# A change to a kernel

A Trainium2 kernel in Tile for eight cores. Each change is traced through the code before it is run; then its result is given, and at the end why.

## The reference

~~~python
import numpy as np
import jax
import jax.numpy as jnp
def _softmax(x, axis=-1):
    return jax.nn.softmax(x, axis=axis)
def _gelu(x):
    return jax.nn.gelu(x, approximate=True)
def _silu(x):
    return jax.nn.silu(x)
def _sigmoid(x):
    return jax.nn.sigmoid(x)
def _layernorm(x, axis=-1, eps=1e-5):
    m = jnp.mean(x, axis=axis, keepdims=True)
    v = jnp.var(x, axis=axis, keepdims=True)
    return (x - m) / jnp.sqrt(v + eps)
def _scatter_add(tgt, idx, src, axis=0):
    return tgt.at[idx].add(src)
def _segment_sum(src, seg, n):
    return jax.ops.segment_sum(src, seg, n)
kernel_name = 'mk_conv_preact_d2_conv_nchw8_71512b'
def setup_float32(seed: int = 0):
    np.random.seed(seed)
    _w = jnp.asarray
    def _rec_inputs():
        import jax
        import jax.numpy as jnp
        _gk = jax.random.key(0)
        x = -9.629e-05 + 1 * jax.random.normal(jax.random.fold_in(_gk, 1), (8, 8, 1024, 1024), jnp.float32)
        return x
    x = _rec_inputs()
    def _L0_conv_setup():
        import jax, jax.numpy as jnp
        import numpy as np
        import math
        B, C_IN, C_OUT = (32, 8, 8)
        H, W = (1024, 1024)
        KH, KW = (3, 3)
        STRIDE = 1
        PAD = 1
        key = jax.random.key(0)
        k1, k2, k3 = jax.random.split(key, 3)
        stdv = math.sqrt(1.0 / (C_IN * KH * KW))
        x = jax.random.normal(k1, (B, C_IN, H, W), dtype=jnp.float32)
        weight = jax.random.uniform(k2, (C_OUT, C_IN, KH, KW), dtype=jnp.float32, minval=-stdv, maxval=stdv)
        bias = jax.random.uniform(k3, (C_OUT,), dtype=jnp.float32, minval=-stdv, maxval=stdv)
        return {'input': x, 'weight': weight, 'bias': bias}
    _L0_conv_all = _L0_conv_setup()
    _L0_conv_in = {k: v for k, v in _L0_conv_all.items() if k in ('weight', 'bias', )}
    del _L0_conv_all
    def _L1_conv_setup():
        import jax, jax.numpy as jnp
        import numpy as np
        key = jax.random.key(0)
        k1, k2, k3 = jax.random.split(key, 3)
        x = jax.random.normal(k1, (16, 8, 1024, 1024), dtype=jnp.float32)
        weight = jax.random.normal(k2, (8, 8, 3, 3), dtype=jnp.float32) * 0.1
        bias = jax.random.normal(k3, (8,), dtype=jnp.float32) * 0.1
        return {'x': x, 'weight': weight, 'bias': bias}
    _L1_conv_all = _L1_conv_setup()
    _L1_conv_in = {k: v for k, v in _L1_conv_all.items() if k in ('weight', 'bias', )}
    del _L1_conv_all
    return {
        "x": x,
        "L0_conv_weight": _L0_conv_in["weight"],
        "L0_conv_bias": _L0_conv_in["bias"],
        "L1_conv_weight": _L1_conv_in["weight"],
        "L1_conv_bias": _L1_conv_in["bias"],
    }
def reference_float32(x, L0_conv_weight, L0_conv_bias, L1_conv_weight, L1_conv_bias):
    import jax
    import jax.numpy as jnp
    def _L0_conv_ref(input, weight, bias):
        import jax, jax.numpy as jnp
        import numpy as np
        import math
        B, C_IN, C_OUT = (32, 8, 8)
        H, W = (1024, 1024)
        KH, KW = (3, 3)
        STRIDE = 1
        PAD = 1
        out = jax.lax.conv_general_dilated(input, weight, window_strides=(STRIDE, STRIDE), padding=[(PAD, PAD), (PAD, PAD)], dimension_numbers=('NCHW', 'OIHW', 'NCHW'))
        return out + bias[None, :, None, None]
    def _L1_conv_ref(x, weight, bias):
        import jax, jax.numpy as jnp
        import numpy as np
        out = jax.lax.conv_general_dilated(x, weight, window_strides=(1, 1), padding=((1, 1), (1, 1)), dimension_numbers=('NCHW', 'OIHW', 'NCHW'))
        return out + bias[None, :, None, None]
    def _gn(v, G=4, eps=1e-5):
        B_, C_, H_, W_ = v.shape
        g = v.reshape(B_, G, C_ // G, H_, W_)
        m = jnp.mean(g, axis=(2, 3, 4), keepdims=True)
        s = jnp.var(g, axis=(2, 3, 4), keepdims=True)
        return ((g - m) / jnp.sqrt(s + eps)).reshape(v.shape)
    def _ln_c(v, eps=1e-6):
        m = jnp.mean(v, axis=1, keepdims=True)
        s = jnp.var(v, axis=1, keepdims=True)
        return (v - m) / jnp.sqrt(s + eps)
    def _ln_t(v, eps=1e-5):
        m = jnp.mean(v, axis=-1, keepdims=True)
        s = jnp.var(v, axis=-1, keepdims=True)
        return (v - m) / jnp.sqrt(s + eps)
    def _to_tokens(v):
        B_, C_, H_, W_ = v.shape
        return v.reshape(B_, C_, H_ * W_).transpose(0, 2, 1)
    def _from_tokens(t, like):
        B_, C_, H_, W_ = like.shape
        return t.transpose(0, 2, 1).reshape(B_, C_, H_, W_)
    x = x + _L0_conv_ref(_gn(x), L0_conv_weight, L0_conv_bias)
    x = x + _L1_conv_ref(_gn(x), L1_conv_weight, L1_conv_bias)
    return x
_drawn_inputs = setup_float32
def setup_float32(seed=0):
    import zlib
    import numpy as np
    out = dict(_drawn_inputs(seed))
    spreads = {}
    factors = {}
    for name, (base, spread) in spreads.items():
        noise = np.random.default_rng([zlib.crc32(name.encode()), seed]).standard_normal(out[name].shape)
        drawn = base * np.exp(spread * noise) if base else spread * noise
        out[name] = jnp.asarray(drawn.astype(out[name].dtype))
    for name, factor in factors.items():
        out[name] = (out[name] * factor).astype(out[name].dtype)
    return out
def setup_inputs():
    return {k: jnp.asarray(v).astype(jnp.bfloat16) for k, v in setup_float32(0).items()}
def reference(**inputs):
    out = reference_float32(**{k: v.astype(jnp.float32) for k, v in inputs.items()})
    return jax.tree.map(lambda v: v.astype(jnp.bfloat16), out)
~~~

## The kernel

This version passes the check below.

~~~python
import numpy as np
import concourse.bass as bass
from concourse import mybir
from concourse.expressions import smax, smin
from concourse.libnrt import PhysicalAddress, get_dma_mask_from_physical, logical_to_physical_core_id
BF = mybir.dt.bfloat16
F32 = mybir.dt.float32
A = mybir.ActivationFunctionType
ALU = mybir.AluOpType
ET = mybir.EngineType
AX = mybir.AxisListType
NIMG = 8
C = 1024
CP = 1026
RING = 6
NORM = float(2 * 1024 * 1024)
PHYS = [[logical_to_physical_core_id(lg, nid, trn_type="TRN2") for lg in range(128)] for nid in range(2)]
GROUPS = [list(range(8))]
class Geo:
    def __init__(self, rows, nb, col):
        self.rows, self.nb, self.col = rows, nb, col
        self.off = 136 if rows == 146 else 116
        self.own = 8 if rows == 146 else 4
        self.order = list(range(1, nb - 1)) + [0, nb - 1]
        ng = rows // 16
        self.groups = []
        for g in [*range(1, ng), 0]:
            self.groups.append((16 * g, 16, self.pieces(16 * g, 16)))
        if rows % 16:
            self.groups.append((16 * ng, 4, self.pieces(16 * ng, 4)))
        else:
            self.groups.append(self.groups.pop(ng - 2))
        pos = {b: k for k, b in enumerate(self.order)}
        self.ready = [max(pos[b] for b, *_ in ps) for _, _, ps in self.groups]
    def pieces(self, r0, n):
        out, r = [], r0
        while r < r0 + n:
            last = r >= 12 * (self.nb - 1)
            b = self.nb - 1 if last else r // 12
            j = r - self.off if last else r % 12
            k = min(12 - j, r0 + n - r)
            out.append((b, j, k, r - r0))
            r += k
        return out
G8 = Geo(128, 11, 24)
G7 = Geo(146, 13, 0)
ACTPOS = (1, 3, 6, 8)
def geo(i):
    return G8 if i < 2 else G7
def input_shard_spec():
    return {}
def _tables():
    p = np.arange(128)
    row, ch = p // 8, p % 8
    grp = ch // 2
    onehot = (grp[:, None] == np.arange(4)[None, :]).astype(np.float32)
    core = np.zeros((8, 128, 56), np.float32)
    def own(idx, lo, up):
        j = row - idx
        return ((j >= lo) & (j < up)).astype(np.float32)[:, None] * onehot
    for pid in range(8):
        for g, w, last in ((G7, pid - 1, 6), (G8, pid, 7)):
            o = g.col
            m = np.ones((128, 4), np.float32)
            if w == 0:
                m[row < 2, 0] = 0
                m[row < 1, 2] = 0
            if w == last:
                m[row >= 14, 1] = 0
                m[row == 13, 3] = 0
            core[pid, :, o:o + 4] = m
            core[pid, :, o + 4:o + 8] = 1 - m
            if w < 0:
                continue
            hi = 12 if g is G8 or w == last else 10
            core[pid, :, o + 8:o + 12] = own(2, 0, 12) * ((g.nb - 1) * 1024 / NORM)
            core[pid, :, o + 12:o + 16] = own(2, g.own, hi) * (1024 / NORM)
            core[pid, :, o + 16:o + 20] = own(1, 0, 12) / NORM
            core[pid, :, o + 20:o + 24] = own(1, g.own, hi) / NORM
        core[pid, :, 48:52] = own(2, 0, 12) / NORM
        core[pid, :, 52:56] = own(2, 0, 12) * ((G8.nb - 1 - len(ACTPOS)) * 1024 / NORM)
    mask = np.zeros((128, 3, 14), np.float32)
    ident = np.zeros((128, 3, 112), np.float32)
    for kh in range(3):
        for o in range(14):
            mask[row - o == kh, kh, o] = 1
    for o in range(14):
        for c in range(8):
            ident[(row == o + 1) & (ch == c), 1, o * 8 + c] = 1
    shared = np.concatenate([mask.reshape(128, -1), ident.reshape(128, -1)], 1)
    sel = np.zeros((4, 128), np.float32)
    sel[grp, p] = 1
    rep = np.zeros((8, 128), np.float32)
    rep[ch, p] = 1
    return core, shared, sel, rep
def kernel(tc, ins, outs):
    nc = tc.nc
    x, out = ins["x"], outs[0]
    core_np, shared_np, sel_np, rep_np = _tables()
    bf = np.dtype(mybir.dt.np(BF))
    d_core = nc.inline_tensor(core_np, name="d_core")
    d_shared = nc.inline_tensor(shared_np.astype(bf), name="d_shared")
    d_sel = nc.inline_tensor(sel_np, name="d_sel")
    d_rep = nc.inline_tensor(rep_np.astype(bf), name="d_rep")
    pid = nc.sync.partition_id()
    base7 = nc.sync.snap(smax(pid - 1, 0) * 146)
    base8 = nc.sync.snap(pid * 128)
    from contextlib import ExitStack
    with ExitStack() as es:
        pool = es.enter_context(tc.sbuf_pool(name="big", bufs=1))
        small = es.enter_context(tc.sbuf_pool(name="small", bufs=2))
        psum = es.enter_context(tc.psum_pool(name="psum", bufs=3))
        psmall = es.enter_context(tc.psum_pool(name="psmall", bufs=2))
        es.enter_context(tc.manual_schedule(engines={ET.Pool, ET.SP, ET.PE, ET.Activation, ET.DVE}))
        X = [pool.tile([128, 13, CP], BF, name=f"x{q}") for q in range(2)]
        Y = [pool.tile([112, 13, CP], BF, name=f"y{q}") for q in range(2)]
        L = [pool.tile([128, 7, CP], BF, name=f"land{q}") for q in range(RING)]
        core = pool.tile([128, 56], F32, name="core")
        shared = pool.tile([128, 42 + 336], BF, name="shared")
        sel = pool.tile([4, 128], F32, name="sel")
        rep = pool.tile([8, 128], BF, name="rep")
        wc = [pool.tile([8, 73], BF, name=f"wc{q}") for q in range(2)]
        T = [pool.tile([128, 3, 112], BF, name="T0"), pool.tile([128, 3, 96], BF, name="T1")]
        rs_ = [pool.tile([128, 73], F32, name=f"rs{q}") for q in range(2)]
        eps = pool.tile([128, 1], F32, name="eps")
        junk = pool.tile([128, C], BF, name="junk")
        junk2 = pool.tile([128, C], BF, name="junk2")
        zero = pool.tile([128, 512], BF, name="zero")
        recv = [pool.tile([4, 8, 2], F32, name=f"recv{q}") for q in range(2)]
        dummy = pool.tile([128, 1], F32, name="dummy")
        nc.vector.memset(eps[:], 1e-5)
        nc.vector.memset(zero[:], 0.0)
        for q in range(2):
            nc.gpsimd.memset(X[q][:, G8.nb:13, :], 0.0)
        nc.scalar.dma_start(out=shared[:], in_=d_shared[:])
        nc.scalar.dma_start(out=rep[:], in_=d_rep[:])
        for q, nm in enumerate(("L0", "L1")):
            with nc.allow_non_contiguous_dma(reason="tiny weights"):
                nc.scalar.dma_start(out=wc[q][:, 0:72].rearrange("i (k o) -> i k o", o=8), in_=ins[f"{nm}_conv_weight"][:].rearrange("o i kh kw -> i (kh kw) o"))
                nc.scalar.dma_start(out=wc[q][:, 72:73], in_=ins[f"{nm}_conv_bias"][:].unsqueeze(1))
        nc.scalar.dma_start(out=core[:], in_=d_core[bass.ds(nc.scalar.partition_id(), 1)].rearrange("a p f -> (a p) f"))
        nc.scalar.dma_start(out=sel[:], in_=d_sel[:])
        nc.scalar.activation(dummy[:], eps[:], A.Sqrt)
        def load(i):
            g = geo(i)
            base = base8 if g is G8 else base7
            xt = X[i % 2]
            xv = x[i].rearrange("c r w -> r c w")
            def go():
                for b in g.order:
                    if b == 0:
                        nc.sync.dma_start(out=xt[16:128, 0, 1:1025], in_=xv[bass.ds(base, 14)])
                        nc.sync.dma_start(out=xt[0:16, 0, 1:1025], in_=xv[bass.ds(smax(base - 2, 0), 2)])
                    elif b == g.nb - 1:
                        nc.sync.dma_start(out=xt[0:112, b, 1:1025], in_=xv[bass.ds(base + (g.off - 2), 14)])
                        nc.sync.dma_start(out=xt[112:128, b, 1:1025], in_=xv[bass.ds(smin(base + (g.off + 12), 1022), 2)])
                    else:
                        nc.sync.dma_start(out=xt[:, b, 1:1025], in_=xv[bass.ds(base + (12 * b - 2), 16)])
            if i < 2:
                go()
            else:
                with tc.If(pid > 0):
                    go()
        load(0)
        load(1)
        masks = shared[:, 0:42].rearrange("p (k o) -> p k o", k=3)
        ident = shared[:, 42:378].rearrange("p (k m) -> p k m", k=3)
        def warm(n):
            ps = psum.tile([128, C], F32, name="ps", tag="conv")
            for _ in range(n):
                nc.tensor.matmul(ps[:, 0:512], lhsT=zero[:, 0:128], rhs=zero[:], start=True, stop=True)
        def spread(q):
            r = psmall.tile([128, 128], F32, name="r", tag="ps")
            nc.tensor.matmul(r[:, 0:73], lhsT=rep[:], rhs=wc[q][:], start=True, stop=True)
            nc.scalar.activation(rs_[q][:], r[:, 0:73], A.Identity)
        def build(q):
            no = 14 if q == 0 else 12
            t = T[q][:].rearrange("p k (o c) -> p k o c", c=8)
            tmp = small.tile([128, 3, no * 8], BF, name="tmp", tag="tmp", bufs=1)
            tv = tmp[:].rearrange("p k (o c) -> p k o c", c=8)
            for kh in range(3):
                mb = masks[:, kh, 0:no].unsqueeze(2).to_broadcast([128, no, 8])
                for kw in range(3):
                    rb = rs_[q][:, kh * 24 + kw * 8:kh * 24 + kw * 8 + 8].unsqueeze(1).to_broadcast([128, no, 8])
                    nc.gpsimd.tensor_tensor((t if kh == 0 else tv)[:, kw], mb, rb, ALU.mult)
                if kh:
                    nc.gpsimd.tensor_tensor(T[q][:], T[q][:], tmp[:], ALU.add)
        def bn_new():
            return small.tile([128, 13, 2, 6], F32, name="bn", tag="bn", bufs=2)
        def bn_block(i, bn, b):
            for h in range(2):
                nc.vector.bn_stats(bn[:, b, h, :], X[i % 2][:, b, 1 + 512 * h:513 + 512 * h])
        def bn_end(i, bn):
            nb = geo(i).nb
            ag = small.tile([128, 2, 2], F32, name="ag", tag="ag")
            nc.vector.bn_aggr(ag[:, 0, :], bn[:, 0:nb - 1].rearrange("p a b s -> p (a b s)"))
            nc.vector.bn_aggr(ag[:, 1, :], bn[:, nb - 1].rearrange("p b s -> p (b s)"))
            sq = small.tile([128, 2], F32, name="sq", tag="sq")
            nc.vector.tensor_tensor(sq[:], ag[:, :, 0], ag[:, :, 0], ALU.mult)
            nc.vector.tensor_tensor(ag[:, :, 1], ag[:, :, 1], sq[:], ALU.add)
            o = geo(i).col
            return [(ag[:, 0, :], o + 8), (ag[:, 1, :], o + 12)]
        nx = [0]
        def exchange(parts):
            pr = psmall.tile([128, 128], F32, name="pr", tag="ps")
            mine = small.tile([4, 2], F32, name="mine", tag="mine")
            k = parts[0][0].shape[0]
            for j, (ap, o) in enumerate(parts):
                nc.tensor.matmul(pr[0:4, 0:2], lhsT=core[0:k, o:o + 4], rhs=ap, start=j == 0, stop=j == len(parts) - 1)
            nc.vector.tensor_copy(mine[:], pr[0:4, 0:2])
            return send_stats(mine)
        def exchange_y(i, acc):
            g = geo(i)
            nb = g.nb
            pr = psmall.tile([128, 128], F32, name="pr", tag="ps")
            mine = small.tile([4, 2], F32, name="mine", tag="mine")
            prv = pr[0:4, 0:2 * nb].rearrange("p (b s) -> p b s", s=2)
            nc.tensor.matmul(prv[:, 0:nb - 1], lhsT=core[0:112, g.col + 16:g.col + 20], rhs=acc[:, 0:nb - 1, :], start=True, stop=True)
            nc.tensor.matmul(prv[:, nb - 1], lhsT=core[0:112, g.col + 20:g.col + 24], rhs=acc[:, nb - 1, :], start=True, stop=True)
            nc.vector.tensor_reduce(out=mine[:], in_=prv.rearrange("p b s -> p s b"), axis=AX.X, op=ALU.add)
            return send_stats(mine)
        def send_stats(mine):
            rv = recv[nx[0] % 2]
            nx[0] += 1
            with tc.collective(replica_groups=GROUPS, shared_outs=[rv[:]], sems=1, stream="st") as cc:
                inc = cc.remote_dma_broadcast_einops(rv[:], mine[:], remote_sem=cc.sems[0], repeat="R p f -> S p R f")
                cc.wait_inc(cc.sems[0], inc, acquire=[rv[:]])
            return rv
        def prep(i, rv, q):
            g = geo(i)
            kk, mm = (128, 112) if q == 0 else (112, 96)
            pb = psmall.tile([128, 128], F32, name="pb", tag="ps")
            nc.tensor.matmul(pb[:, 0:16], lhsT=sel[:], rhs=rv[:].rearrange("p r s -> p (r s)"), start=True, stop=True)
            dst = (X if q == 0 else Y)[i % 2]
            st = small.tile([128, 8], F32, name="st", tag="st", bufs=4)
            nc.vector.tensor_reduce(out=st[:, 0:2], in_=pb[:, 0:16].rearrange("p (r s) -> p s r", s=2), axis=AX.X, op=ALU.add)
            nc.vector.scalar_tensor_tensor(out=st[:, 2:3], in0=st[:, 0:1], scalar=st[:, 0:1], in1=st[:, 1:2], op0=ALU.mult, op1=ALU.subtract)
            nc.vector.tensor_scalar(st[:, 2:3], st[:, 2:3], -1.0, 0.0, ALU.mult, ALU.max)
            nc.scalar.activation(st[:, 3:4], st[:, 2:3], A.Sqrt, bias=eps[:])
            hl = small.tile([128, 2], BF, name="hl", tag="hl", bufs=4)
            nc.vector.tensor_copy(hl[:, 0:1], st[:, 0:1])
            nc.vector.tensor_copy(dst[0:kk, 0:g.nb, 0:CP:CP - 1], hl[0:kk, 0:1].unsqueeze(2).to_broadcast([kk, g.nb, 2]))
            nc.vector.tensor_tensor(hl[:, 1:2], st[:, 0:1], hl[:, 0:1], ALU.subtract)
            nc.vector.reciprocal(st[:, 4:5], st[:, 3:4])
            w = small.tile([128, 3, 112], BF, name="w", tag="w", bufs=4)
            for kw in range(3):
                nc.vector.scalar_tensor_tensor(out=w[0:kk, kw, 0:mm], in0=T[q][0:kk, kw], scalar=st[0:kk, 4:5], in1=ident[0:kk, kw, 0:mm], op0=ALU.mult, op1=ALU.add)
            nc.vector.tensor_tensor(st[:, 5:6], rs_[q][:, 72:73], st[:, 0:1], ALU.add)
            nc.vector.tensor_scalar(st[:, 6:8], core[:, g.col + 4 + 2 * q:g.col + 6 + 2 * q], hl[:, 0:1], None, ALU.mult)
            return dict(i=i, q=q, w=w, st=st, hl=hl, pb=pb, c=None)
        def prep_tail(P):
            i, q, w, st, hl, pb = P["i"], P["q"], P["w"], P["st"], P["hl"], P["pb"]
            g = geo(i)
            kk, mm = (128, 112) if q == 0 else (112, 96)
            dst = (X if q == 0 else Y)[i % 2]
            for j in range(6):
                kw, s = j // 2, j % 2
                nc.tensor.matmul(pb[0:mm, 32:33], lhsT=w[0:kk, kw, 0:mm], rhs=hl[0:kk, s:s + 1], start=j == 0, stop=j == 5)
            c = small.tile([112, 1], F32, name="c", tag="c", bufs=4)
            nc.vector.tensor_tensor(c[0:mm], st[0:mm, 5:6], pb[0:mm, 32:33], ALU.subtract)
            lo, up = (0, 16) if q == 0 else (0, 8)
            l = g.nb - 1
            m = g.col + 2 * q
            nc.vector.tensor_scalar(dst[lo:up, 0, :], dst[lo:up, 0, :], core[lo:up, m:m + 1], st[lo:up, 6:7], ALU.mult, ALU.add)
            nc.vector.tensor_scalar(dst[96:kk, l, :], dst[96:kk, l, :], core[96:kk, m + 1:m + 2], st[96:kk, 7:8], ALU.mult, ALU.add)
            P["c"] = c
        def conv(P, b):
            i, q, w = P["i"], P["q"], P["w"]
            src = (X if q == 0 else Y)[i % 2]
            kk, mm = (128, 112) if q == 0 else (112, 96)
            ps = psum.tile([128, C], F32, name="ps", tag="conv")
            for kw in range(3):
                for h in range(2):
                    nc.tensor.matmul(ps[0:mm, h * 512:h * 512 + 512], lhsT=w[0:kk, kw, 0:mm], rhs=src[0:kk, b, h * 512 + kw:h * 512 + kw + 512], start=kw == 0, stop=kw == 2)
            if P["c"] is None:
                prep_tail(P)
            return ps
        def c0blk(P, acc, b):
            ps = conv(P, b)
            yb = Y[P["i"] % 2][:, b, 1:1025]
            nc.scalar.activation(yb, ps[0:112], A.Identity, bias=P["c"][:], accum_out=acc[:, b, 0:1])
            nc.vector.scalar_tensor_tensor(out=junk[0:112], in0=yb, scalar=1.0, in1=yb, op0=ALU.mult, op1=ALU.mult, accum_out=acc[:, b, 1:2])
        def c1blk(P, b):
            ps = conv(P, b)
            nc.scalar.activation(Y[P["i"] % 2][0:96, b, 1:1025], ps[0:96], A.Identity, bias=P["c"][0:96])
        ns = [0]
        def step(i, grp, split=False):
            g = geo(i)
            r0, n, pieces = grp
            k = ns[0]
            ns[0] += 1
            land = L[k % RING]
            yt = Y[i % 2]
            with tc.collective(replica_groups=GROUPS, shared_outs=[land[:]], sems=2, stream=f"s{k % 4}") as cc:
                for arm in tc.SwitchCoreId([ET.Pool], n=256):
                    ph = PHYS[arm.node_id_4 & 1]
                    r = arm.logical % 8
                    root = arm.logical - r
                    tgt = PhysicalAddress.from_phys(ph[root])
                    if r == 0:
                        cc.wait_entry_barrier(synchronizes=[land[:]])
                        for q, (a, z) in enumerate(((0, 3), (3, 7))):
                            inc = sum(bin(get_dma_mask_from_physical(ph[root + s + 1], ph[root])).count("1") for s in range(a, z))
                            cc.wait_inc(cc.sems[q], inc, acquire=[land[:, a:z]])
                    else:
                        m = get_dma_mask_from_physical(arm.pa.phys, tgt.phys)
                        sem = cc.sems[0 if r <= 3 else 1].sem
                        pcs = [([yt[8 * j:8 * (j + c), b]], [bass.Dst(land[8 * d:8 * (d + c), r - 1], rid=tgt.rid, pnc=tgt.pnc, write_sem=sem)]) for b, j, c, d in pieces]
                        cc.remote_dma_fused([bass.RemoteDMATransfer(dma_engine_mask=m, pieces=pcs)])
            ov = out[i].rearrange("c r w -> r c w")
            def store(s):
                first = (s + 1 if g is G8 else s) * g.rows + r0
                rows = n if n == 16 or s == 6 else 2
                nc.sync.dma_start(out=ov[first:first + rows], in_=land[0:8 * rows, s, 1:1025])
            def local():
                if g is G8:
                    for b, j, c, d in pieces:
                        nc.sync.dma_start(out=ov[r0 + d:r0 + d + c], in_=yt[8 * j:8 * (j + c), b, 1:1025])
            with tc.If(pid == 0):
                local()
                for s in range(3 if split else 7):
                    store(s)
            if split:
                with tc.If(pid == 0):
                    for s in range(3, 7):
                        store(s)
        spread(0)
        warm(16)
        spread(1)
        bn = bn_new()
        accx = small.tile([128, 2, len(ACTPOS)], F32, name="accx", tag="accx", bufs=1)
        g = geo(0)
        for k, b in enumerate(g.order):
            if k in ACTPOS:
                j = ACTPOS.index(k)
                xb = X[0][:, b, 1:1025]
                nc.scalar.activation(junk2[:], xb, A.Identity, accum_out=accx[:, 0, j:j + 1])
                nc.scalar.activation(junk2[:], xb, A.Square, accum_out=accx[:, 1, j:j + 1])
            else:
                bn_block(0, bn, b)
        build(0)
        warm(12)
        ag = small.tile([128, 3, 2], F32, name="ag0", tag="ag0", bufs=1)
        bnp = small.tile([128, G8.nb, 12], F32, name="bnp", tag="bnp", bufs=1)
        dv = [b for k, b in enumerate(g.order[:-1]) if k not in ACTPOS]
        for j, b in enumerate(dv):
            nc.gpsimd.tensor_copy(bnp[:, j, :], bn[:, b].rearrange("p h s -> p (h s)"))
        nc.vector.tensor_reduce(out=ag[:, 2, :], in_=accx[:], axis=AX.X, op=ALU.add)
        nc.vector.bn_aggr(ag[:, 0, :], bnp[:, 0:len(dv)].rearrange("p a s -> p (a s)"))
        nc.vector.bn_aggr(ag[:, 1, :], bn[:, g.nb - 1].rearrange("p b s -> p (b s)"))
        sq = small.tile([128, 2], F32, name="sq", tag="sq")
        nc.vector.tensor_tensor(sq[:], ag[:, 0:2, 0], ag[:, 0:2, 0], ALU.mult)
        nc.vector.tensor_tensor(ag[:, 0:2, 1], ag[:, 0:2, 1], sq[:], ALU.add)
        rv = exchange([(ag[:, 0, :], 52), (ag[:, 1, :], g.col + 12), (ag[:, 2, :], 48)])
        bn1 = bn_new()
        o1 = list(geo(1).order)
        for _ in range(2):
            bn_block(1, bn1, o1.pop(0))
        warm(8)
        P0 = prep(0, rv, 0)
        warm(6)
        build(1)
        acc = small.tile([112, 13, 2], F32, name="acc", tag="acc")
        for k, b in enumerate(g.order):
            c0blk(P0, acc, b)
            if k in (2, 5, 8):
                bn_block(1, bn1, o1.pop(0))
        load(2)
        rv = exchange_y(0, acc)
        for _ in range(2):
            bn_block(1, bn1, o1.pop(0))
        warm(8)
        P1 = prep(0, rv, 1)
        warm(6)
        bnx = bn1
        left = o1
        for i in range(NIMG):
            g = geo(i)
            todo = list(zip(g.ready, g.groups))
            done = [0]
            more = i + 1 < NIMG
            def c1(n):
                for _ in range(n):
                    if done[0] == g.nb:
                        return
                    c1blk(P1, g.order[done[0]])
                    while todo and todo[0][0] <= done[0]:
                        step(i, todo.pop(0)[1], split=i == 0 and len(todo) == len(g.groups) - 1)
                    done[0] += 1
            if more:
                if i == 0:
                    c1(2)
                for b in left:
                    bn_block(i + 1, bnx, b)
                rv = exchange(bn_end(i + 1, bnx))
                c1(2)
                P0 = prep(i + 1, rv, 0)
                c1(1)
                acc = small.tile([112, 13, 2], F32, name="acc", tag="acc")
                gn = geo(i + 1)
                if i + 2 < NIMG:
                    bnx = bn_new()
                    left = list(geo(i + 2).order)
                else:
                    left = []
                n1 = g.nb - 4 - done[0]
                sent = 0
                for k, b in enumerate(gn.order):
                    c0blk(P0, acc, b)
                    if left:
                        bn_block(i + 2, bnx, left.pop(0))
                    want = (k + 1) * n1 // gn.nb
                    c1(want - sent)
                    sent = want
                if i + 3 < NIMG:
                    load(i + 3)
                rv = exchange_y(i + 1, acc)
                c1(3)
                P1n = prep(i + 1, rv, 1)
                c1(99)
                P1 = P1n
            else:
                c1(99)
~~~

## The check

Each version is built for the chip and then run in the instruction-level simulator with its race detector on. The run must end, and the outputs must be finite and agree with the reference within bounds. A version can fail by a data race, a semaphore race, a deadlock, NaN or inf, wrong values, a read of memory that it has not written, or a refusal by the build. The simulator fills memory that was never written with NaN and refuses most reads of bytes that still belong to an earlier tile. Tile gives a tile its slot at its first write; tiles of one tag take their slots in the order in which the code first writes them, while other ready work may be reordered; a deadlock over slots is found when the kernel is built.

## Change 1, to the kernel above

~~~diff
--- before.py
+++ after.py
@@ -130,17 +130,17 @@
         dummy = pool.tile([128, 1], F32, name="dummy")
         nc.vector.memset(eps[:], 1e-5)
         nc.vector.memset(zero[:], 0.0)
-        for q in range(2):
-            nc.gpsimd.memset(X[q][:, G8.nb:13, :], 0.0)
+        nc.scalar.activation(dummy[:], eps[:], A.Sqrt)
+        def weights(eng, q, nm):
+            with nc.allow_non_contiguous_dma(reason="tiny weights"):
+                eng.dma_start(out=wc[q][:, 0:72].rearrange("i (k o) -> i k o", o=8), in_=ins[f"{nm}_conv_weight"][:].rearrange("o i kh kw -> i (kh kw) o"))
+                eng.dma_start(out=wc[q][:, 72:73], in_=ins[f"{nm}_conv_bias"][:].unsqueeze(1))
+        nc.scalar.dma_start(out=rep[:], in_=d_rep[:])
+        weights(nc.scalar, 0, "L0")
         nc.scalar.dma_start(out=shared[:], in_=d_shared[:])
-        nc.scalar.dma_start(out=rep[:], in_=d_rep[:])
-        for q, nm in enumerate(("L0", "L1")):
-            with nc.allow_non_contiguous_dma(reason="tiny weights"):
-                nc.scalar.dma_start(out=wc[q][:, 0:72].rearrange("i (k o) -> i k o", o=8), in_=ins[f"{nm}_conv_weight"][:].rearrange("o i kh kw -> i (kh kw) o"))
-                nc.scalar.dma_start(out=wc[q][:, 72:73], in_=ins[f"{nm}_conv_bias"][:].unsqueeze(1))
-        nc.scalar.dma_start(out=core[:], in_=d_core[bass.ds(nc.scalar.partition_id(), 1)].rearrange("a p f -> (a p) f"))
-        nc.scalar.dma_start(out=sel[:], in_=d_sel[:])
-        nc.scalar.activation(dummy[:], eps[:], A.Sqrt)
+        weights(nc.gpsimd, 1, "L1")
+        nc.gpsimd.dma_start(out=core[:], in_=d_core[bass.ds(nc.gpsimd.partition_id(), 1)].rearrange("a p f -> (a p) f"))
+        nc.gpsimd.dma_start(out=sel[:], in_=d_sel[:])
         def load(i):
             g = geo(i)
             base = base8 if g is G8 else base7
@@ -187,9 +187,9 @@
                     nc.gpsimd.tensor_tensor(T[q][:], T[q][:], tmp[:], ALU.add)
         def bn_new():
             return small.tile([128, 13, 2, 6], F32, name="bn", tag="bn", bufs=2)
-        def bn_block(i, bn, b):
+        def bn_block(i, bn, b, slot=None):
             for h in range(2):
-                nc.vector.bn_stats(bn[:, b, h, :], X[i % 2][:, b, 1 + 512 * h:513 + 512 * h])
+                nc.vector.bn_stats(bn[:, b if slot is None else slot, h, :], X[i % 2][:, b, 1 + 512 * h:513 + 512 * h])
         def bn_end(i, bn):
             nb = geo(i).nb
             ag = small.tile([128, 2, 2], F32, name="ag", tag="ag")
@@ -284,14 +284,46 @@
             ps = conv(P, b)
             nc.scalar.activation(Y[P["i"] % 2][0:96, b, 1:1025], ps[0:96], A.Identity, bias=P["c"][0:96])
         ns = [0]
-        def step(i, grp, split=False):
-            g = geo(i)
+        pending = []
+        def near_far(root, ph):
+            return [sum(bin(get_dma_mask_from_physical(ph[root + s + 1], ph[root])).count("1") for s in range(a, z)) for a, z in ((0, 3), (3, 7))]
+        def stores(i, grp, land, split):
+            g = geo(i)
+            r0, n, pieces = grp
+            ov = out[i].rearrange("c r w -> r c w")
+            yt = Y[i % 2]
+            def local():
+                if g is G8:
+                    for b, j, c, d in pieces:
+                        nc.sync.dma_start(out=ov[r0 + d:r0 + d + c], in_=yt[8 * j:8 * (j + c), b, 1:1025])
+            def full(s):
+                first = (s + 1 if g is G8 else s) * g.rows + r0
+                nc.sync.dma_start(out=ov[first:first + 16], in_=land[:, s, 1:1025])
+            def tail():
+                for r in range(2):
+                    rows = out[i][:, r0 + r:r0 + r + 6 * 146 + 1:146].rearrange("c s w -> s c w")
+                    nc.sync.dma_start(out=rows, in_=land[56 * r:56 * r + 56, 0, 1:1025])
+                nc.sync.dma_start(out=ov[1022:1024], in_=land[112:128, 0, 1:1025])
+            with tc.If(pid == 0):
+                if n == 16:
+                    local()
+                    for s in range(3 if split else 7):
+                        full(s)
+                else:
+                    tail()
+            if split:
+                with tc.If(pid == 0):
+                    for s in range(3, 7):
+                        full(s)
+        def step(i, grp, lag):
             r0, n, pieces = grp
             k = ns[0]
             ns[0] += 1
             land = L[k % RING]
             yt = Y[i % 2]
             with tc.collective(replica_groups=GROUPS, shared_outs=[land[:]], sems=2, stream=f"s{k % 4}") as cc:
+                pending.append((cc, i, grp, land))
+                due = [pending.pop(0) for _ in range(len(pending) - lag)]
                 for arm in tc.SwitchCoreId([ET.Pool], n=256):
                     ph = PHYS[arm.node_id_4 & 1]
                     r = arm.logical % 8
@@ -299,37 +331,31 @@
                     tgt = PhysicalAddress.from_phys(ph[root])
                     if r == 0:
                         cc.wait_entry_barrier(synchronizes=[land[:]])
-                        for q, (a, z) in enumerate(((0, 3), (3, 7))):
-                            inc = sum(bin(get_dma_mask_from_physical(ph[root + s + 1], ph[root])).count("1") for s in range(a, z))
-                            cc.wait_inc(cc.sems[q], inc, acquire=[land[:, a:z]])
+                        for c2, _, g2, l2 in due:
+                            for q, inc in enumerate(near_far(root, ph)):
+                                c2.wait_inc(c2.sems[q], inc, acquire=[l2[:, 0:3] if q == 0 else l2[:, 3:7]] if g2[1] == 16 else [l2[:, 0]])
                     else:
                         m = get_dma_mask_from_physical(arm.pa.phys, tgt.phys)
                         sem = cc.sems[0 if r <= 3 else 1].sem
-                        pcs = [([yt[8 * j:8 * (j + c), b]], [bass.Dst(land[8 * d:8 * (d + c), r - 1], rid=tgt.rid, pnc=tgt.pnc, write_sem=sem)]) for b, j, c, d in pieces]
+                        if n == 16:
+                            moves = [(b, j, c, 8 * d, r - 1) for b, j, c, d in pieces]
+                        else:
+                            ((b, j, _, _),) = pieces
+                            moves = [(b, j + q, 1, 56 * q + 8 * (r - 1), 0) for q in range(2)]
+                            if r == 7:
+                                moves.append((b, j + 2, 2, 112, 0))
+                        pcs = [([yt[8 * j:8 * (j + c), b]], [bass.Dst(land[p:p + 8 * c, t], rid=tgt.rid, pnc=tgt.pnc, write_sem=sem)]) for b, j, c, p, t in moves]
                         cc.remote_dma_fused([bass.RemoteDMATransfer(dma_engine_mask=m, pieces=pcs)])
-            ov = out[i].rearrange("c r w -> r c w")
-            def store(s):
-                first = (s + 1 if g is G8 else s) * g.rows + r0
-                rows = n if n == 16 or s == 6 else 2
-                nc.sync.dma_start(out=ov[first:first + rows], in_=land[0:8 * rows, s, 1:1025])
-            def local():
-                if g is G8:
-                    for b, j, c, d in pieces:
-                        nc.sync.dma_start(out=ov[r0 + d:r0 + d + c], in_=yt[8 * j:8 * (j + c), b, 1:1025])
-            with tc.If(pid == 0):
-                local()
-                for s in range(3 if split else 7):
-                    store(s)
-            if split:
-                with tc.If(pid == 0):
-                    for s in range(3, 7):
-                        store(s)
+            for _, i2, g2, l2 in due:
+                stores(i2, g2, l2, k == 0)
         spread(0)
         warm(16)
         spread(1)
+        build(0)
+        g = geo(0)
+        dv = [b for k, b in enumerate(g.order[:-1]) if k not in ACTPOS]
         bn = bn_new()
         accx = small.tile([128, 2, len(ACTPOS)], F32, name="accx", tag="accx", bufs=1)
-        g = geo(0)
         for k, b in enumerate(g.order):
             if k in ACTPOS:
                 j = ACTPOS.index(k)
@@ -337,87 +363,86 @@
                 nc.scalar.activation(junk2[:], xb, A.Identity, accum_out=accx[:, 0, j:j + 1])
                 nc.scalar.activation(junk2[:], xb, A.Square, accum_out=accx[:, 1, j:j + 1])
             else:
-                bn_block(0, bn, b)
-        build(0)
+                bn_block(0, bn, b, dv.index(b) if b in dv else None)
         warm(12)
         ag = small.tile([128, 3, 2], F32, name="ag0", tag="ag0", bufs=1)
-        bnp = small.tile([128, G8.nb, 12], F32, name="bnp", tag="bnp", bufs=1)
-        dv = [b for k, b in enumerate(g.order[:-1]) if k not in ACTPOS]
-        for j, b in enumerate(dv):
-            nc.gpsimd.tensor_copy(bnp[:, j, :], bn[:, b].rearrange("p h s -> p (h s)"))
+        nc.vector.bn_aggr(ag[:, 0, :], bn[:, 0:len(dv)].rearrange("p a b s -> p (a b s)"))
+        nc.vector.bn_aggr(ag[:, 1, :], bn[:, g.nb - 1].rearrange("p b s -> p (b s)"))
         nc.vector.tensor_reduce(out=ag[:, 2, :], in_=accx[:], axis=AX.X, op=ALU.add)
-        nc.vector.bn_aggr(ag[:, 0, :], bnp[:, 0:len(dv)].rearrange("p a s -> p (a s)"))
-        nc.vector.bn_aggr(ag[:, 1, :], bn[:, g.nb - 1].rearrange("p b s -> p (b s)"))
         sq = small.tile([128, 2], F32, name="sq", tag="sq")
         nc.vector.tensor_tensor(sq[:], ag[:, 0:2, 0], ag[:, 0:2, 0], ALU.mult)
         nc.vector.tensor_tensor(ag[:, 0:2, 1], ag[:, 0:2, 1], sq[:], ALU.add)
         rv = exchange([(ag[:, 0, :], 52), (ag[:, 1, :], g.col + 12), (ag[:, 2, :], 48)])
         bn1 = bn_new()
         o1 = list(geo(1).order)
-        for _ in range(2):
-            bn_block(1, bn1, o1.pop(0))
-        warm(8)
+        bn_block(1, bn1, o1.pop(0))
+        warm(3)
         P0 = prep(0, rv, 0)
-        warm(6)
+        warm(4)
         build(1)
+        for q in range(2):
+            nc.gpsimd.memset(X[q][:, G8.nb:13, :], 0.0)
         acc = small.tile([112, 13, 2], F32, name="acc", tag="acc")
         for k, b in enumerate(g.order):
             c0blk(P0, acc, b)
-            if k in (2, 5, 8):
+            if k in (1, 3, 5):
                 bn_block(1, bn1, o1.pop(0))
         load(2)
+        warm(8)
         rv = exchange_y(0, acc)
-        for _ in range(2):
-            bn_block(1, bn1, o1.pop(0))
-        warm(8)
+        bn_block(1, bn1, o1.pop(0))
+        warm(5)
         P1 = prep(0, rv, 1)
         warm(6)
-        bnx = bn1
-        left = o1
         for i in range(NIMG):
             g = geo(i)
             todo = list(zip(g.ready, g.groups))
             done = [0]
-            more = i + 1 < NIMG
             def c1(n):
                 for _ in range(n):
                     if done[0] == g.nb:
                         return
                     c1blk(P1, g.order[done[0]])
                     while todo and todo[0][0] <= done[0]:
-                        step(i, todo.pop(0)[1], split=i == 0 and len(todo) == len(g.groups) - 1)
+                        grp = todo.pop(0)[1]
+                        lag = 0 if ns[0] < 2 else 1 if ns[0] < 4 else 2
+                        step(i, grp, 0 if i == NIMG - 1 and not todo else lag)
                     done[0] += 1
-            if more:
-                if i == 0:
-                    c1(2)
-                for b in left:
-                    bn_block(i + 1, bnx, b)
-                rv = exchange(bn_end(i + 1, bnx))
+            if i == 0:
                 c1(2)
-                P0 = prep(i + 1, rv, 0)
+                for b in o1:
+                    bn_block(1, bn1, b)
+                rv = exchange(bn_end(1, bn1))
+                c1(2)
+                P0 = prep(1, rv, 0)
                 c1(1)
-                acc = small.tile([112, 13, 2], F32, name="acc", tag="acc")
-                gn = geo(i + 1)
-                if i + 2 < NIMG:
-                    bnx = bn_new()
-                    left = list(geo(i + 2).order)
-                else:
-                    left = []
-                n1 = g.nb - 4 - done[0]
-                sent = 0
-                for k, b in enumerate(gn.order):
-                    c0blk(P0, acc, b)
-                    if left:
-                        bn_block(i + 2, bnx, left.pop(0))
-                    want = (k + 1) * n1 // gn.nb
-                    c1(want - sent)
-                    sent = want
-                if i + 3 < NIMG:
-                    load(i + 3)
-                rv = exchange_y(i + 1, acc)
-                c1(3)
-                P1n = prep(i + 1, rv, 1)
+            if i + 1 == NIMG:
                 c1(99)
-                P1 = P1n
-            else:
-                c1(99)
+                break
+            acc = small.tile([112, 13, 2], F32, name="acc", tag="acc")
+            gn = geo(i + 1)
+            ahead = i + 2 < NIMG
+            left = list(geo(i + 2).order) if ahead else []
+            bnx = bn_new() if ahead else None
+            n1, sent = g.nb - 5 - done[0], 0
+            for k, b in enumerate(gn.order):
+                c0blk(P0, acc, b)
+                if left:
+                    bn_block(i + 2, bnx, left.pop(0))
+                want = (k + 1) * n1 // gn.nb
+                c1(want - sent)
+                sent = want
+            if i + 3 < NIMG:
+                load(i + 3)
+            rv = exchange_y(i + 1, acc)
+            for b in left:
+                bn_block(i + 2, bnx, b)
+            c1(2)
+            if ahead:
+                rx = exchange(bn_end(i + 2, bnx))
+            c1(2)
+            P1n = prep(i + 1, rv, 1)
+            if ahead:
+                P0 = prep(i + 2, rx, 0)
+            c1(99)
+            P1 = P1n
~~~

### Trace

1. The hunks in order.
- Prologue: the X memset leaves the start; `dummy` Sqrt comes first; L1 weights, `core` and `sel` move to the Pool DMA queue.
- `bn_block` gains `slot`; `bnp` and its Pool copies go.
- `stores` is split out of `step`. A `pending` list delays `wait_inc` and stores by `lag`. The 4-row tail is packed into `land[:, 0]`.
- `build(0)` moves before the statistics; the X memset moves after `build(1)`.
- The main loop is reordered: `exchange(bn_end(i + 2, bnx))` comes before `prep(i + 1, rv, 1)`.

2. Prologue. Does each reader still find its bytes? `wc[1]`, `core` and `sel` are whole tiles written by DMA, ahead in program order of `spread(1)`, the first `exchange` and `prep`. GpSimd may issue plain DMAs, and no cast occurs (`d_core` and `d_sel` are F32 into F32 tiles). Tile supplies the waits. `eps` is memset before the Sqrt. Closed.

3. The X memset covers blocks 11 and 12 of both X tiles. Images 0 and 1 have `nb` 11, so they touch blocks 0..10 only. The first reader of block 11 is `bn_block` for image 2, after the memset and after `load(2)`. On core 0, which skips `load(2)`, zeros remain. Closed by the order of `memset`, then `load(2)`.

4. Statistics. `order` is 1..9, 0, 10 and ACTPOS is 1, 3, 6, 8, so `dv` is 1, 3, 5, 6, 8, 0 in slots 0..5. Block 10 is not in `dv` and takes slot 10. `bn[:, 0:6]` and `bn[:, 10]` are both fully written, and column 52 is weighted by 6 * 1024. The counts agree.

5. Does `recv` get overwritten early? `rv` and `rx` take opposite slots of two. `prep(i + 1, rv, 1)` and `prep(i + 2, rx, 0)` both follow before the next iteration's `exchange_y`, and `shared_outs=[rv[:]]` declares the buffer. Image i+2's thirteen `bn_block` calls finish before `bn_end`: for i = 0, 11 run in the loop and 2 after it. `load(i + 3)` fills the X tile of image i+1, whose `c0blk` calls are complete. Closed.

6. Lag arithmetic. k=0 and 1 have lag 0, so one is due each. k=2 has lag 1 with one pending: none due. k=3: one due. k=4 has lag 2 with two pending: none due. From k=5 one is due, item k-2. The last step has lag 0 and three due. Stream `s{k % 4}` returns at k+4 and L at k+6, both after the wait at k+2. Whether a collective object accepts `wait_inc` after its `with` block is not in the printed lines; no fault is taken from it.

7. Tail packing. `pieces(144, 4)` gives one piece, (12, 8, 4, 0). Core r sends rows 8 and 9 to partitions 8(r-1) and 56+8(r-1); core 7 also sends rows 10 and 11 (source partitions 80..95) to 112..127. The store slices rows 144+q, step 146, seven of them, ending at 1020 and 1021; rows 1022..1023 come from partitions 112..127. This equals the old mapping. Both semaphore waits acquire `l2[:, 0]` before `tail()` reads. Indices closed.

8. The deferred stores read more than `land`. `local()` does `in_=yt[8 * j:8 * (j + c), b, 1:1025]` with `yt = Y[i % 2]`. Is Y still image i's when it runs late? G8 groups run in order 1, 2, 3, 4, 5, 6, 0, 7. For image 0 these are steps 0..7, all within i=0, because `c1(99)` drains it. At k=7 the due item is 5, so items 6 (group 0) and 7 (group 7) remain pending. They are stored at k=8 and k=9, which belong to image 1.

9. Follow i=1. `done[0]` is 0 and no `c1` precedes the loop. `gn` is G7 with nb 13, and `n1 = 11 - 5 - 0 = 6`. `want` is 0, 0, 1, 1, 2 for loop k = 0..4. Image 1's first group covers rows 16..31, in blocks 1 and 2, so its ready position is 1: the second `c1blk`, at loop k=4. By then `c0blk(P0, acc, b)` for image 2 has written `Y[0][:, b, 1:1025]` for b = 1, 2, 3, 4, 5. No `If` guards those writes, so core 0 makes them too.

10. Item 6 is then stored. `pieces(0, 16)` is (0, 0, 12, 0) and (1, 0, 4, 12). Block 0 is at position 11 of image 2's order and still holds image 0. Block 1 does not: partitions 0..31 of `Y[0][:, 1]` now hold image 2's first-layer output. Core 0 sends these to image 0, rows 12..15. Tile orders this read after the earlier-traced overwrite, so it is no race, and the bytes are written and finite.

11. Item 7 at k=9: the third `c1blk` comes at loop k=6, when blocks 1..7 are overwritten. Group 7 reads blocks 9 and 10, still intact. Image 1 repeats the fault: items 14 and 15 are stored at k=16 and 17, in i=2 with n1 = 8. Two `c1blk` calls are reached at loop k=3, after image 3's `c0blk` overwrote `Y[1]` block 1. Rows 12..15 of image 1 are hit as well. From image 2 on, G7 has no local store, and remote sends stay in their own step.

12. Size of the error. On core 0, `X[0]` block 1 still holds image 0's input, since `load(2)` is skipped there. The stored value is about the first-layer result without the second convolution, whose weights of 0.1 over 72 taps give about 0.85 of spread. The affected region is 8 of 8192 image rows, all eight channels: large per element, small in an aggregate norm.

13. Weighing. The stale Y read follows from program order on every schedule. The deferred `wait_inc` is unproven either way and the remaining places closed. The forecast is finite, wrong rows 12..15 in images 0 and 1; a bound taken only over a whole-array norm is the main way it could be missed.

Verdict before the run: it gives wrong values (chance of passing: 14 in 100).

### Result

The version gave wrong values.

~~~text
AssertionError: relative error 3.827049e-02 > 2e-2
assert 0.038270486952875535 < 0.02
~~~

## Trying a fix

Steps 8 to 11 found it: deferred `local()` reads overwritten Y. Eight of 8192 rows give sqrt(1/1024) = 0.031; if the 3.827049e-02 is a norm ratio, those rows are off by about 1.22 times their size, against the limit 2e-2. Only `local()` must return to its own step.

~~~diff
--- before.py
+++ after.py
@@ -292,9 +292,4 @@
             r0, n, pieces = grp
             ov = out[i].rearrange("c r w -> r c w")
-            yt = Y[i % 2]
-            def local():
-                if g is G8:
-                    for b, j, c, d in pieces:
-                        nc.sync.dma_start(out=ov[r0 + d:r0 + d + c], in_=yt[8 * j:8 * (j + c), b, 1:1025])
             def full(s):
                 first = (s + 1 if g is G8 else s) * g.rows + r0
@@ -307,5 +302,4 @@
             with tc.If(pid == 0):
                 if n == 16:
-                    local()
                     for s in range(3 if split else 7):
                         full(s)
@@ -347,4 +341,9 @@
                         pcs = [([yt[8 * j:8 * (j + c), b]], [bass.Dst(land[p:p + 8 * c, t], rid=tgt.rid, pnc=tgt.pnc, write_sem=sem)]) for b, j, c, p, t in moves]
                         cc.remote_dma_fused([bass.RemoteDMATransfer(dma_engine_mask=m, pieces=pcs)])
+            if geo(i) is G8:
+                ov = out[i].rearrange("c r w -> r c w")
+                with tc.If(pid == 0):
+                    for b, j, c, d in pieces:
+                        nc.sync.dma_start(out=ov[r0 + d:r0 + d + c], in_=yt[8 * j:8 * (j + c), b, 1:1025])
             for _, i2, g2, l2 in due:
                 stores(i2, g2, l2, k == 0)
~~~

Each local store is now traced in its own step, before the next-but-one image's `c0blk` writes that Y tile, so Tile makes the overwrite wait for the read. The landed rows keep their lag, and each L tile is stored four steps before reuse. No tile is added; sixteen short `If` blocks are. The remaining risk is a second fault hidden behind the value error, such as an ordering fault around the deferred waits; that is judged small. Chance of passing: 88 in 100.

The patched version passed the check.

The pass confirms that moving `local()` back into its own step cures the fault; the patched version was not run on a chip. The row-by-row size of the old error was computed, not measured. It gives up only the deferral of core 0's own rows and keeps it for `land`. The forecast's "stored four steps before reuse" is exact only from step 3 on: steps 0 and 1 leave six, step 2 leaves five.

## Why change 1 failed

The rule is Tile's: it orders accesses as the program traces them, so a deferred store reads whatever Y then holds. The kernel before the change was protected because `step` issued `local()` itself, and the `c0blk` calls that rewrite that Y tile are traced only after the image's last step. Every such overwrite had to wait for the store's read. A chip would store the same wrong rows, since the wrong read follows from program order.

The trace in hindsight. Steps 8 to 10 decided it, and their k, block and loop numbers recount correctly. Step 10's "now hold image 2's first-layer output" is inexact: on core 0 `load(2)` is skipped, so it is the first layer of image 0's input, under image 2's statistics; step 12 then names that input.

Step 12's "first-layer result without the second convolution" is false for the row it is stored to: the values are first-layer output, but of the row before. In block b, the last one apart, partition 8*o is row 12b-1+o after layer one and row 12b+o after layer two, so rows 11..14 land in rows 12..15. In a whole-array norm (likely; its formula is not printed), an error of 0.85 alone, against an RMS near 1.43, would give about 0.0186, under the limit; the row shift lifts it over.

Step 6's doubt about the late `wait_inc` is settled: both the failing and the patched version were built with it and ran to the comparison, and the patched one passed. By default the call executes nothing; it declares a count, and this core's later accesses to the acquired buffers wait for it, so the stores from `land` that follow it are still guarded.

To carry over. When a store is deferred behind a pipeline lag, check every buffer it reads, not only the landing buffer the lag was made for, against the next writer of that buffer in program order.
